# A change to a kernel

A Trainium2 kernel in raw Bass. Each change is traced through the code before it is run; then its result is given, and at the end why.

## The inputs

From the reference program:

~~~python
kernel_name = 'mk_early_fusion_d1_tok_img768_r4_7f7ecd'
~~~

The reference program's inputs, by name, type and shape:

~~~text
x: float32 [16, 3, 224, 224]
txt: float32 [16, 512, 192]
L0_tok_W: float32 [192, 768]
L0_tok_b: float32 [192]
L0_attn_W_in: float32 [192, 902]
L0_attn_conv_w: float32 [512, 4]
L0_attn_conv_b: float32 [512]
L0_attn_dt_bias: float32 [6]
L0_attn_A_log: float32 [6]
L0_attn_D: float32 [6]
L0_attn_norm_w: float32 [384]
L0_attn_W_out: float32 [384, 192]
L0_ffn_Ws: float32 [192, 9]
L0_ffn_bs: float32 [9]
L0_ffn_W1: float32 [9, 192, 768]
L0_ffn_b1: float32 [9, 768]
L0_ffn_W2: float32 [9, 768, 192]
L0_ffn_b2: float32 [9, 192]
~~~

## The kernel

This version passes the check below. Parts that the changes do not touch are left out, as marked.

~~~python
import numpy as np
from contextlib import ExitStack
import concourse.bass as bass
from concourse import mybir
TIMES = 16
N_PATCH = 196
N_TEXT = 512
POSITIONS = N_PATCH + N_TEXT
D = 192
DK0 = 128
DK1 = D - DK0
P = 128
POS_TILE = P // TIMES
GT = 3
GROUPS = -(-POSITIONS // (POS_TILE * GT))
TILES = GROUPS * GT
TOKENS = POSITIONS * TIMES
TEXT_TILES = N_TEXT // POS_TILE
ROWS = TILES * P
# ... lines 20 to 24 left out
EXPERTS = 9
D_FF = 768
FCH = D_FF // P
SLOT = 2 * P
# ... lines 29 to 35 stand in the diff
PK = 2 * D
E_ROWS = DK1 + 2
HOT = 10
SLOTS_AT_ONCE = 6
SLOTS_AHEAD = 4
UNITS = 3
class Group:
    def __init__(self, j, r, cycle=2, text=False):
        self.j, self.r, self.cycle, self.text = j, r, cycle, text
        self.par = r % 2
    @property
    def n(self):
        return self.j * self.cycle + self.r
    def shift(self, d):
        q = self.r + d
        return Group(self.j + q // self.cycle, q % self.cycle, self.cycle, self.text)
def at_least(eng, sem, value):
    if isinstance(value, int) and value <= 0:
        return
    eng.wait_ge(sem, value)
def settle(eng, always):
    eng.sem_inc(always, 1)
class Chain:
    def __init__(self, eng, sem, n, per):
        self.eng, self.sem, self.n, self.per, self.k = eng, sem, n, per, 0
# ... lines 61 to 65 left out
    def link(self, ins):
        self.step(ins)
        self.sync()
    def done(self):
        assert self.k == self.per, (self.k, self.per)
def build_kernel(nc, x, txt, tok_W, tok_b, W_in, conv_w, conv_b, dt_bias, A_log, D_skip, norm_w, W_out,
                 Ws, bs, W1, b1, W2, b2, out):
    f32, bf16, f16, i32 = mybir.dt.float32, mybir.dt.bfloat16, mybir.dt.float16, mybir.dt.int32
    ALU, ACT, AX = mybir.AluOpType, mybir.ActivationFunctionType, mybir.AxisListType
    h_rows = nc.dram_tensor("h_rows", (ROWS, D), f32).ap()
    ffn_rows = nc.dram_tensor("ffn_rows", (ROWS, ROW_W), f32).ap()
# ... lines 77 to 80 left out
    with ctx:
# ... lines 82 to 85 left out
        def sems(name, n):
            return [sem(f"{name}{i}") for i in range(n)]
# ... lines 88 to 100 left out
        ident_h = sb("ident_h", [P, P], f16)
        magnitude, magnitude_all, bits, scale, inverse = [sb(n, [P, 4]) for n in
# ... lines 103 to 123 left out
        W1A, W1B, W1D, W1E = [w_h[:, i * E1W:(i + 1) * E1W].rearrange("p (e f) -> p e f", e=EXPERTS) for i in range(4)]
        W2hi, W2lo = [w_h[:, 4 * E1W + i * E2W:4 * E1W + (i + 1) * E2W].rearrange("p (e c d) -> p e c d", e=EXPERTS, c=FCH)
# ... lines 126 to 132 left out
        RB = 2 * 3 * 14
        ET = N_PATCH // 2
# ... lines 135 to 138 left out
        zeros = w_all[:, o + 4 * D:o + 6 * D]
# ... lines 140 to 149 left out
        arena = sb("arena", [P, ARENA])
# ... lines 151 to 154 left out
        class Area:
            def __init__(self, at=0):
                self.at = at
            def take(self, size, parts=P):
                a = arena[0:parts, self.at:self.at + size]
                self.at += size
                assert self.at <= ARENA, self.at
                return a
# ... lines 163 to 175 left out
        rows = [k3(r, ROW_W) for r in rows_flat]
        rows_h = [k3(r.bitcast(f16), 2 * ROW_W) for r in rows_flat]
        n32 = k3(ar.take(GT * D), D)
# ... lines 179 to 194 left out
        neg1, shift1, neg2, shift2 = [ar.take(GT) for _ in range(4)]
        st2 = ar.take(GT * 6)
        mv2 = ar.take(GT * 2)
        var2 = ar.take(GT)
        rs2 = ar.take(GT)
        ssq = ar.take(GT)
        ms = ar.take(GT)
        rsy = ar.take(GT)
        SH = GT * HEADS
        dtv, nabs, u_, den, rec, s_, w_, ser, relu, dts = [ar.take(SH) for _ in range(10)]
        A_causal = ar.take(HEADS * TIMES)
        lmax, rsum, rrec = [ar.take(GT) for _ in range(3)]
        ld_, le_, cand = [ar.take(GT * EXPERTS) for _ in range(3)]
        co = Area()
# ... lines 209 to 226 stand in the diff
        no_add = rt.take(OWN * TILES)
        to_slot = rt.take(OWN * TILES).rearrange("p (e k) -> p e k", e=OWN)
        iota_q = rt.take(P // 2).bitcast(bf16)
        iota_i16 = rt.take((SLOT_TILES + 1) // 2).bitcast(bf16)[:, 0:SLOT_TILES]
        iota_i = rt.take(SLOT_TILES)
        row_p1 = rt.take(1)
        seg0, count, before, total_e, tiles_e, tile_end, slot0 = [rt.take(OWN) for _ in range(7)]
        slot, is_pad, is_common = [rt.take(TILES) for _ in range(3)]
        slot_q, slot_i = [rt.take(TILES // 2).bitcast(bf16) for _ in range(2)]
        SL = SLOT_TILES
        at_q = [rt.take(HOT * P // 2).bitcast(bf16).rearrange("p (k q) -> p k q", q=P) for _ in range(2)]
        at_i = [rt.take(HOT * SL).bitcast(bf16).rearrange("p (k t i) -> p k t i", t=2, i=SL) for _ in range(2)]
        sums, = [rt.take(2 * SL)]
        row_f, empty, time_f, past = rt.take(SL), rt.take(SL), rt.take(SL), rt.take(SLOTS * OWN).rearrange("p (i e) -> p i e", e=OWN)
        expert_f = rt.take(SLOTS)
        ints = [rt.take(TILES).bitcast(i32) for _ in range(3)]
# ... lines 243 to 248 stand in the diff
        ld_w = sem("ld_w")
        ld_pw = sem("ld_pw")
# ... lines 251 to 263 left out
        ld_pix = sems("ld_pix", 2)
        pad_zeroed = sem("pad_zeroed")
# ... lines 266 to 280 left out
        ld_res = sems("ld_res", 2)
# ... lines 282 to 311 left out
        h2_done = sem("h2_done")
# ... lines 313 to 324 left out
        st_rows = sems("st_rows", 2)
        st_cols = sems("st_cols", 2)
        c_ready = sem("c_ready")
        e_ready = sem("e_ready")
        ld_cols = sems("ld_cols", 2)
        ld_rows = sems("ld_rows", 2)
        c1_mm = sem("c1_mm")
        c_gelu = sem("c_gelu")
        c_hi_done = sem("c_hi_done")
        c_lo_done = sem("c_lo_done")
        c2_mm = sem("c2_mm")
        c_w_done = sem("c_w_done")
        c_bias = sem("c_bias")
        base_done = sem("base_done")
        st_base = sems("st_base", 2)
        st_out = sems("st_out", 2)
# ... lines 341 to 344 left out
        hot_p = sem("hot_p")
        hot_mm = sem("hot_mm")
# ... lines 347 to 352 stand in the diff
        fx_mm = sem("fx_mm")
        fx_ev = sem("fx_ev")
        hid_mm = sem("hid_mm")
        gelu_done = sem("gelu_done")
        hi_done = sem("hi_done")
        lo_done = sem("lo_done")
        two_mm = sem("two_mm")
        mix_done = sem("mix_done")
# ... lines 361 to 382 left out
        O_BANK, O_COL = (1, 1, 0), (0, D, 0)
# ... lines 384 to 387 left out
        def valid(group, total=GROUPS):
            n = group.n
            return not isinstance(n, int) or 0 <= n < total
# ... lines 391 to 397 stand in the diff
            with eng.Fori(loop0 // cycle, loop1 // cycle) as j:
                for r in range(cycle):
                    step(Group(j, r, cycle))
            for n in range(loop1, last):
                step(Group(n // cycle, n % cycle, cycle))
        def patch_pipeline(eng, step, besides=None):
# ... lines 404 to 409 left out
            return n // 2 - 2 if isinstance(n, int) and 4 <= n < SPLIT_END and n % 2 == 0 else None
        def low_of(group):
# ... lines 412 to 423 stand in the diff
            return 2 if isinstance(group.n, int) and group.n == GROUPS - 1 else GT
        def loop_ended(eng):
            for r in range(2):
                eng.wait_ge(st_rows[r], 16 * (GROUPS // 2))
                eng.wait_ge(st_cols[r], 16 * (GROUPS // 2))
            eng.wait_ge(lg_mm, GROUPS)
# ... lines 430 to 439 stand in the diff
            g = G_m[:, k, :].rearrange("p (n j) -> p n j", j=TIMES).unsqueeze(1).to_broadcast([P, HEADS, POS_TILE, TIMES])
            d = decay.rearrange("p (k h j) -> p k h j", k=GT, h=HEADS)[:, k].unsqueeze(2).to_broadcast([P, HEADS, POS_TILE, TIMES])
            return eng.tensor_tensor(M_all[:, k].rearrange("p h (n j) -> p h n j", j=TIMES), g, d, ALU.mult)
        @block.sync
        def _(sp):
# ... lines 445 to 447 left out
            def load_pix(group):
                for u in range(2):
                    row0 = group.n * RB
                    if not isinstance(row0, int):
                        row0 = sp.snap(row0)
                    at_least(sp, pix_cut, group.n * 2 + u - 1)
                    sp.dma_start(pix[u], x_blocks[bass.ds(row0, RB), u * HALF:(u + 1) * HALF]).then_inc(ld_pix[u], 16)
            def load_stage(e):
                one = lambda ap: ap[bass.ds(e, 1)].rearrange("a p f -> p (a f)") if len(ap.shape) == 3 else ap[bass.ds(e, 1)]
                sp.dma_start(stage[:, 0:D_FF], one(W1[:, 0:DK0, :])).then_inc(ld_stage, 16)
                for i in range(2):
                    sp.dma_start(stage[i * DK1:(i + 1) * DK1, D_FF:2 * D_FF], one(W1[:, DK0:D, :])).then_inc(ld_stage, 16)
                sp.dma_start(stage[:, 2 * D_FF:STAGE].rearrange("p (a c d) -> p a c d", a=1, d=D),
                             W2.rearrange("e (c p) d -> p e c d", p=P)[:, bass.ds(e, 1)]).then_inc(ld_stage, 16)
            load_pix(Group(0, 1))
            def patch_step(s):
# ... lines 464 to 466 left out
                if valid(prv, 8):
                    for b in range(2):
# ... lines 469 to 472 left out
                        sp.dma_start(emb_rows[:, bass.ds(entry, 1)], hp[b].unsqueeze(1)).then_inc(st_emb[b], 16)
# ... lines 474 to 476 left out
            def load_tokens(dst, group, done):
                text = isinstance(group.n, int) and group.n * GT < TEXT_TILES or not isinstance(group.n, int) and group.text
                for k in range(GT):
                    tile = group.n * GT + k
                    if text and (not isinstance(tile, int) or tile < TEXT_TILES):
                        n0 = tile * POS_TILE
                        if not isinstance(n0, int):
                            n0 = sp.snap(n0)
                        sp.dma_start(dst[:, k, :], txt[:, bass.ds(n0, POS_TILE), :].rearrange("b n d -> n b d")).then_inc(done, 16)
                    else:
                        row0 = tile * P
                        if not isinstance(row0, int):
                            row0 = sp.snap(row0)
                        sp.dma_start(dst[:, k, :], h_rows[bass.ds(row0, P), :]).then_inc(done, 16)
            def load_h(group):
                at_least(sp, x32_done, group.n - 1)
# ... lines 493 to 505 stand in the diff
                    row0 = sp.snap(row0)
                at_least(sp, t3_ev, 3 * (group.n + 1))
                sp.dma_start(n_cols[bass.ds(row0, P), :], n_turned).then_inc(st_cols[group.par], 16)
            def step(group):
                if valid(group.shift(-3)):
# ... lines 511 to 540 left out
            sp.wait_ge(pad_zeroed, 32)
            sp.wait_ge(st_emb[0], 16 * 8)
            sp.wait_ge(st_emb[1], 16 * 8)
            def load_cols(group):
                row0 = group.n * P
                if not isinstance(row0, int):
                    row0 = sp.snap(row0)
                at_least(sp, c1_mm, 3 * (group.n - 1))
                sp.dma_start(c_cols[group.par].rearrange("p a t -> p (a t)"), n_cols[bass.ds(row0, P), :]).then_inc(ld_cols[group.par], 16)
                sp.dma_start(c_E[group.par][0:DK1, :], n_cols[bass.ds(row0, DK1), 2 * GT * P:3 * GT * P]).then_inc(ld_cols[group.par], 16)
            def row_block(group):
                row0 = group.n * (GT * P)
                if not isinstance(row0, int):
                    row0 = sp.snap(row0)
                n = tiles_of(group)
                return ffn_rows[bass.ds(row0, n * P), :].rearrange("(k p) d -> p k d", p=P), c_rows[group.par][:, 0:n]
            def load_c_rows(group):
# ... lines 558 to 568 stand in the diff
                    n0 = tile * POS_TILE + (N_PATCH if tile < TEXT_TILES else -N_TEXT)
                    n = POS_TILE if tile < TEXT_TILES else min(POS_TILE, N_PATCH - n0)
                    sp.dma_start(out[:, n0:n0 + n, :].rearrange("b n d -> n b d"),
                                 c_rows[group.par][0:n * TIMES, k, 0:D]).then_inc(st_out[group.par], 16)
            def common_step(group):
                nxt, prv = group.shift(1), group.shift(-1)
                if group.n < 0:
                    load_cols(nxt)
                    load_cols(group.shift(2))
                if valid(prv):
                    store_base(prv)
                    store_out(prv)
                if group.n >= 0 and valid(group.shift(2)):
                    load_cols(group.shift(2))
                if valid(nxt):
                    load_c_rows(nxt)
            for n in range(SPLIT_END, GROUPS):
                step(Group(n // 2, n % 2))
            for r in range(2):
                sp.wait_ge(st_rows[r], 16 * 2)
# ... lines 589 to 600 left out
            for n in range(SLOTS):
# ... lines 602 to 604 left out
                sp.dma_start(b2_row[t.r], b2_rows[bass.ds(e, 1), :].to_broadcast([P, D])).then_inc(f_bias[t.r], 16)
            for k in range(2):
                for r in range(2):
                    sp.wait_ge(f_out[k][r], 16 * ((SLOTS - r + 1) // 2))
        @block.gpsimd
        def _(pool):
            pool.memset(zeros, 0.0).then_inc(prep_g, 1)
# ... lines 612 to 617 left out
            pool.memset(minus_half[:, :], -0.5).then_inc(prep_g, 1)
            pool.wait_ge(prep_g, 6)
# ... lines 620 to 626 stand in the diff
                               pattern=[[-1, P]], channel_multiplier=1).then_inc(prep_g, 1)
            pool.affine_select(out=causal[:, :], in_=causal[:, :], compare_op=ALU.is_ge, fill=0.0, base=0,
                               pattern=[[1, P]], channel_multiplier=-1).then_inc(prep_g, 1)
            pool.wait_ge(prep_g, 9)
            pool.affine_select(out=later[:, :], in_=later[:, :], compare_op=ALU.is_ge, fill=0.0, base=TIMES - 1,
# ... lines 632 to 638 left out
            for dst, rows_ in ((Wa, W_in[0:DK0, :]), (Wb[0:DK1], W_in[DK0:D, :]), (Wb[DK1:P], W_in[DK0:D, :])):
                pool.dma_start(dst[:, 0:768], rows_[:, 0:768]).then_inc(ld_w, 16)
                pool.dma_start(dst[:, PROJ:IN_W], rows_[:, 768:896]).then_inc(ld_w, 16)
                pool.dma_start(dst[:, 768:PROJ], rows_[:, 896:902]).then_inc(ld_w, 16)
# ... lines 643 to 657 left out
            def power(src, dst, sem_, group, scale, ready, count, times=1.0):
# ... lines 659 to 661 left out
                neg, shift, mean = {id(rs1): (neg1, shift1, mv1), id(rs2): (neg2, shift2, mv2), id(rsy): (None, None, None)}[id(dst)]
# ... lines 663 to 674 left out
            def step(group):
                nxt, prv, pp, p3, after = group.shift(1), group.shift(-1), group.shift(-2), group.shift(-3), group.shift(2)
# ... lines 677 to 711 left out
            pool.iota(iota_q, [[1, P]], base=0, channel_multiplier=0, allow_small_or_imprecise_dtypes=True).then_inc(rt_g, 1)
            pool.iota(iota_i, [[1, SL]], base=0, channel_multiplier=0, allow_small_or_imprecise_dtypes=True).then_inc(rt_g, 1)
            pool.iota(iota_i16, [[1, SL]], base=0, channel_multiplier=0, allow_small_or_imprecise_dtypes=True).then_inc(rt_g, 1)
            pool.iota(row_p1, [[1, 1]], base=1, channel_multiplier=1, allow_small_or_imprecise_dtypes=True).then_inc(rt_g, 1)
# ... lines 716 to 719 left out
            for j in range(TILES // HOT):
                hot, k0 = at_i[j % 2], j * HOT
                pool.wait_ge(hot_i, j + 1)
                pool.tensor_tensor(hot[:, :, 0, :], hot[:, :, 1, :], iota_i16[:, k0:k0 + HOT].unsqueeze(2).to_broadcast([P, HOT, SL]), ALU.mult).then_inc(hot_k, 1)
# ... lines 724 to 733 stand in the diff
                    i = 2 * t.n + k
# ... lines 735 to 740 stand in the diff
                    pool.wait_ge(mix_done, i + 1)
                    pool.indirect_dma_start(out_rows, bass.IndirectOffsetOnAxis(ap=out_ids[:, i:i + 1], axis=0),
                                            mixed[t.par][k], None,
                                            bounds_check=TOKENS - 1, oob_is_err=False).then_inc(f_out[k][t.par], 16)
            def slot_step(t):
                if slot_valid(t.shift(SLOTS_AHEAD)):
                    gather(t.shift(SLOTS_AHEAD))
                if slot_valid(t.shift(-1)):
                    scatter(t.shift(-1))
            slot_pipeline(slot_step)
        @block.scalar
        def _(act):
# ... lines 753 to 758 left out
            def bias_rows():
                act.wait_ge(bias_v, 2)
                for r in range(2):
                    act.dma_start(WiE[DK1 + r:DK1 + r + 1, :], in_bias_h[:, r, :]).then_inc(ld_bias, 16)
# ... lines 763 to 772 left out
            def step(group):
                nxt, prv, pp, p3 = group.shift(1), group.shift(-1), group.shift(-2), group.shift(-3)
# ... lines 775 to 804 left out
                def move_split(AC, DD, E, sem_):
                    act.activation(AC, ps[:, 0, 0:384].bitcast(f16).rearrange("p (a k t) -> p a k t", a=2, k=GT), ACT.Copy).then_inc(sem_, 1)
                    src = ps[:, 1, 0:192].bitcast(f16).rearrange("p (k t) -> p k t", k=GT)
                    act.activation(DD, src, ACT.Copy).then_inc(sem_, 1)
                    act.activation(E[0:DK1], src[0:DK1], ACT.Copy).then_inc(sem_, 1)
# ... lines 810 to 814 left out
                tanh(1)
                if valid(p3):
# ... lines 817 to 823 stand in the diff
                if valid(nxt):
                    at_least(act, ln1_p, 4 * (nxt.n + 1))
# ... lines 826 to 833 left out
                if valid(group):
# ... lines 835 to 839 left out
                    act.activation(u_, nabs, ACT.Exp, scale=-1.0).then_inc(u_done, 1)
# ... lines 841 to 863 left out
                if valid(p3):
                    at_least(act, lg_read, p3.n + 1)
                    act.activation(le_, ld_, ACT.Exp, scale=inv_logit[:, 0:1]).then_inc(sm_exp, 1)
# ... lines 867 to 869 left out
                if e is not None:
                    act.activation(W2hi[:, e].rearrange("p c d -> p (c d)"), stage[:, 2 * D_FF:STAGE], ACT.Identity, scale=scale[:, 3:4]).then_inc(cv_hi, 1)
            pipeline(act, step, loop0=SPLIT_END, last=FIRST_LAST)
            def common_step(group):
                if valid(group):
                    w = tiles_of(group) * P
                    for i in range(GT):
                        b = c_pair(group, i)
                        if isinstance(group.n, int) and group.n == 0 and i == 0:
                            act.wait_ge(y2_done, GT * GROUPS)
                            act.wait_ge(G_mm, GROUPS)
                        at_least(act, c1_mm, GT * group.n + i + 1)
                        at_least(act, c_lo_done, GT * group.n + i - 1)
                        act.activation(c_g32[b][:, :, 0:w], ps[:, C_BANK[b]:C_BANK[b] + 2, 0:w], ACT.Gelu, scale=inv_h[:, 0:1]).then_inc(c_gelu, 1)
                        at_least(act, c_gelu, GT * group.n + i + 1)
# ... lines 885 to 895 stand in the diff
                        at_least(act, two_mm, 2 * (t.n - 1))
                        act.activation(g_hi[t.par][:, 2 * i:2 * i + 2, :], g32[i].rearrange("p (c t) -> p c t", c=2), ACT.Identity,
                                       scale=g_scale[:, 0:1]).then_inc(hi_done, 1)
            slot_pipeline(slot_step)
        @block.vector
        def _(dve):
# ... lines 902 to 912 left out
                dve.tensor_copy(*pix_move(group, u, 2, *WP_BANKS[2])).then_inc(pix_ev_v, 1)
            ch = Chain(dve, prep_v, 0, 0)
# ... lines 915 to 920 stand in the diff
            dve.wait_ge(prep_pe, 1)
            for n, bank in enumerate((0, 7, 4)):
# ... lines 923 to 970 left out
            def round_up(src_a, src_b, bias, bias_hl, by, out_):
                A, B, DD, E = out_
                sc.step(dve.tensor_scalar(A[:, :], src_a, by, None, ALU.mult))
                sc.step(dve.tensor_scalar(DD[:, :], src_b, by, None, ALU.mult))
            def rest_a(src_a, src_b, bias, bias_hl, by, out_):
                A, B, DD, E = out_
                sc.link(dve.tensor_scalar(bias_hl[0], bias, by[0:1], None, ALU.mult))
                sc.step(dve.scalar_tensor_tensor(B[:, :], src_a, by, A[:, :], ALU.mult, ALU.subtract))
            def rest_b(src_a, src_b, bias, bias_hl, by, out_):
                A, B, DD, E = out_
# ... lines 981 to 1010 left out
            def statistics(ch, st, mv, src):
                for k in range(GT):
                    ch.step(dve.bn_stats(st[:, 6 * k:6 * k + 6], src[:, k]))
                ch.sync()
                settle(dve, settled_v)
                for k in range(GT):
                    ch.step(dve.bn_aggr(mv[:, 2 * k:2 * k + 2], st[:, 6 * k:6 * k + 6]))
                ch.done()
# ... lines 1019 to 1064 left out
            def step(group):
                nxt, prv, pp, p3 = group.shift(1), group.shift(-1), group.shift(-2), group.shift(-3)
# ... lines 1067 to 1118 left out
                if ln_on:
# ... lines 1120 to 1122 left out
                    statistics(c1, st1, mv1, h_in[after.par])
                if valid(pp):
                    at_least(dve, rsy_c, 2 * (pp.n + 1))
# ... lines 1126 to 1140 stand in the diff
                if dt_on:
                    at_least(dve, u_done, group.n + 1)
                    cd.step(dve.tensor_scalar(den, u_, 2.0, None, ALU.add))
# ... lines 1144 to 1278 left out
            def name_rows():
                dve.wait_ge(hot_mm, TILES // HOT)
                rc.link(dve.tensor_copy(sums, ps[:, HOT_BANK, 0:2 * SL]))
                rc.link(dve.tensor_scalar(empty, sums[:, SL:2 * SL], 0.5, float(ROWS), ALU.is_lt, ALU.mult))
# ... lines 1283 to 1288 stand in the diff
                rc.link(dve.tensor_copy(row_f, row_tmp))
            def name_places():
                rc.step(dve.tensor_scalar(empty, row_f, N_TEXT - 0.5, -float(POSITIONS), ALU.is_gt, ALU.mult))
                rc.link(dve.tensor_scalar(sums[:, 0:SL], row_f, POSITIONS - 0.5, float(POSITIONS), ALU.is_gt, ALU.mult))
                rc.link(dve.scalar_tensor_tensor(empty, empty, float(N_PATCH), sums[:, 0:SL], ALU.add, ALU.add))
                rc.link(dve.tensor_tensor(row_f, row_f, empty, ALU.add))
                rc.link(dve.scalar_tensor_tensor(row_f, time_f, float(POSITIONS), row_f, ALU.mult, ALU.add))
                dve.tensor_copy(out_ids, row_f).then_inc(rt_done, 1)
# ... lines 1297 to 1321 left out
            def common_step(group):
                prv = group.shift(-1)
                def low_half(i):
                    if not valid(group):
                        return
                    b, w = c_pair(group, i), tiles_of(group) * P
                    at_least(dve, c_hi_done, GT * group.n + i + 1)
                    at_least(dve, c2_mm, GT * (group.n - 1))
                    dve.scalar_tensor_tensor(c_lo[group.par][:, 2 * i:2 * i + 2, 0:w], c_g32[b][:, :, 0:w], g_scale[:, 0:1],
                                             c_hi[group.par][:, 2 * i:2 * i + 2, 0:w], ALU.mult, ALU.subtract).then_inc(c_lo_done, 1)
                def add_common(k):
                    if not valid(prv) or k >= tiles_of(prv):
                        return
                    at_least(dve, c2_mm, GT * prv.n + k + 1)
                    at_least(dve, c_bias, GT * prv.n + k + 1)
                    dve.scalar_tensor_tensor(c_rows[prv.par][:, k, 0:D], ps[:, C_OUT[c_pair(prv, k)], 0:D], c_w[prv.par][:, k:k + 1],
                                             c_rows[prv.par][:, k, 0:D], ALU.mult, ALU.add).then_inc(base_done, 1)
                def add_bias():
                    if not valid(prv):
                        return
                    at_least(dve, c_w_done, 2 * (prv.n + 1))
                    for k in range(tiles_of(prv)):
                        dve.scalar_tensor_tensor(c_rows[prv.par][:, k, 0:D], b2_common[:, :], c_w[prv.par][:, k:k + 1],
                                                 c_rows[prv.par][:, k, 0:D], ALU.mult, ALU.add).then_inc(c_bias, 1)
                if valid(prv):
                    n = tiles_of(prv)
                    at_least(dve, ld_rows[prv.par], 16 * (prv.j + 1))
                    at_least(dve, base_done, GT * (prv.n - 1))
                    at_least(dve, st_base[prv.par], 16 * prv.j)
                    w_now = weights[:, bass.ds(prv.n * GT, n)]
                    w_route = c_rows[prv.par][:, 0:n, D:D + 1].rearrange("p k a -> p (k a)")
                    dve.tensor_scalar(c_w[prv.par][:, 0:n], w_now, neg_inv_out[:, 0:1], inv_out[:, 0:1], ALU.mult, ALU.add).then_inc(c_w_done, 1)
                    dve.tensor_scalar(w_route, w_now, inv_out[:, 0:1], None, ALU.mult).then_inc(c_w_done, 1)
                low_half(0)
                add_bias()
                low_half(1)
                add_common(0)
                add_common(1)
                low_half(2)
                route_step(group)
                add_common(2)
            drain_and_common(dve, step, common_step)
            def slot_step(t):
                nxt, prv = t.shift(1), t.shift(-1)
                def low_half(i):
                    if not slot_valid(t):
                        return
                    dve.wait_ge(hi_done, UNITS * t.n + i + 1)
                    at_least(dve, two_mm, 2 * (t.n - 1))
                    cs = slice(2 * i, 2 * i + 2)
                    dve.scalar_tensor_tensor(g_lo[t.par][:, cs, :], g32[i].rearrange("p (c t) -> p c t", c=2), g_scale[:, 0:1],
                                             g_hi[t.par][:, cs, :], ALU.mult, ALU.subtract).then_inc(lo_done, 1)
                low_half(0)
                low_half(1)
# ... lines 1376 to 1398 stand in the diff
            pe.wait_ge(prep_g, 3)
            pe.wait_ge(ld_pw, 16)
            pw = patch_W.rearrange("p a (i q c) -> p a i q c", i=2, c=3)
            for c, bank in enumerate((0, 7, 4)):
# ... lines 1403 to 1410 left out
            def patch_step(s):
# ... lines 1412 to 1430 left out
                if valid(prv, 8):
                    at_least(pe, pix_ev_a, 2 * (prv.n + 1))
                    at_least(pe, pix_ev_v, 2 * (prv.n + 1))
                    for b in range(2):
# ... lines 1435 to 1439 left out
                        for f in range(2):
                            for m in range(6):
                                c, u = m // 2, m % 2
                                col = (b * 3 + c) * N_PATCH + f * ET
# ... lines 1444 to 1451 left out
            def step(group, between=None):
                nxt, prv, pp, p3 = group.shift(1), group.shift(-1), group.shift(-2), group.shift(-3)
                par = group.par
                def split_T(src, sem_):
                    AC, DD = ps[:, 0, :].bitcast(f16), ps[:, 1, :].bitcast(f16)
# ... lines 1457 to 1600 left out
            def common_step(group, only=None):
                prv = group.shift(-1)
                def first_layer(i):
# ... lines 1604 to 1606 left out
                    T, E = c_cols[group.par], c_E[group.par]
# ... lines 1608 to 1620 left out
                def second_layer(k):
# ... lines 1622 to 1628 left out
                    for c in range(FCH):
                        hi, lo = c_hi[prv.par][:, c, k * P:(k + 1) * P], c_lo[prv.par][:, c, k * P:(k + 1) * P]
# ... lines 1631 to 1647 left out
            pe.wait_ge(c_ready, 1)
            step(Group(FIRST_LAST // 2, FIRST_LAST % 2), lambda: common_step(Group(0, 0), 0))
# ... lines 1650 to 1698 stand in the diff
        'L0_ffn_b1', 'L0_ffn_W2', 'L0_ffn_b2']
_OUTS = [((TIMES, POSITIONS, D), 'float32')]
# ... lines 1701 to 1717 left out
~~~

## The check

Each version is built for the chip and then run in the instruction-level simulator with its race detector on. The run must end, and the outputs must be finite and agree with the reference within bounds. A version can fail by a data race, a semaphore race, a deadlock, NaN or inf, wrong values, a read of memory that it has not written, or a refusal by the build. The simulator fills memory that was never written with NaN and refuses most reads of bytes that still belong to an earlier tile.

## Change 1, to the kernel above

~~~diff
--- before.py
+++ after.py
@@ -29,7 +29,8 @@
 OWN = EXPERTS - 1
 SLOTS = (TOKENS + OWN * (SLOT - 1)) // SLOT
 SLOT_TILES = SLOTS * (SLOT // P)
-ROW_W = 2 * D + 1
+HALF_W = D + 1
+ROW_W = 2 * HALF_W
 EPS = 1e-5
 LOG1P_TERMS = 7
 X_SCALE = 2.0 ** 10
@@ -209,18 +210,29 @@
         c_cols = [co.take(3 * GT * P // 2).bitcast(f16).rearrange("p (a t) -> p a t", a=3) for _ in range(2)]
         c_E = [co.take(GT * P // 2).bitcast(f16) for _ in range(2)]
         c_rows = [k3(co.take(GT * (D + 1)), D + 1) for _ in range(2)]
+        CO_G32 = co.at
         c_g32 = [co.take(2 * GT * P).rearrange("p (a t) -> p a t", a=2) for _ in range(2)]
+        CO_HI = co.at
+        CO_LO = CO_HI + 2 * (FCH * GT * P // 2)
         c_hi, c_lo = [[co.take(FCH * GT * P // 2).bitcast(f16).rearrange("p (c t) -> p c t", c=FCH) for _ in range(2)] for _ in range(2)]
         c_w = [co.take(GT) for _ in range(2)]
-        ex = Area()
+        ex = Area(co.at)
         tok_row = [[ex.take(ROW_W) for _ in range(2)] for _ in range(SLOTS_AT_ONCE)]
         tok_h = [[t.bitcast(f16) for t in pair_] for pair_ in tok_row]
-        fT = [ex.take(3 * SLOT // 2).bitcast(f16).rearrange("p (i t) -> p i t", i=3) for _ in range(2)]
-        g32 = [ex.take(2 * SLOT) for _ in range(UNITS)]
-        g_hi, g_lo = [[ex.take(FCH * SLOT // 2).bitcast(f16).rearrange("p (c t) -> p c t", c=FCH) for _ in range(2)] for _ in range(2)]
-        mixed = [[ex.take(D) for _ in range(2)] for _ in range(2)]
         b2_row = [ex.take(D) for _ in range(SLOTS_AT_ONCE)]
-        rt = Area(max(co.at, ex.at))
+        turned = lambda ap: ap.bitcast(f16).rearrange("p (i t) -> p i t", i=3)
+        halves = lambda ap: ap.bitcast(f16).rearrange("p (c t) -> p c t", c=FCH)
+        TURNED, HALVES = 3 * SLOT // 2, FCH * SLOT // 2
+        first_free, hi_free, late, last_free = Area(CO_G32), Area(CO_LO), Area(CO_HI + FCH * GT * P // 2 - 384), Area(CO_LO + HALVES)
+        fT = [None, turned(first_free.take(TURNED))]
+        g32 = [first_free.take(2 * SLOT) for _ in range(UNITS)]
+        assert first_free.at <= late.at
+        g_hi, g_lo = [halves(hi_free.take(HALVES)), None], [halves(late.take(HALVES)), None]
+        g_hi[1], g_lo[1] = halves(late.take(HALVES)), halves(last_free.take(HALVES))
+        mixed = [[last_free.take(D) for _ in range(2)] for _ in range(2)]
+        assert late.at <= CO_LO and last_free.at <= co.at
+        rt = Area(ex.at)
+        fT[0] = turned(rt.take(TURNED))
         fE = [rt.take(SLOT // 2).bitcast(f16) for _ in range(2)]
         onehot = rt.take(OWN * TILES).rearrange("p (e k) -> p e k", e=OWN)
         running = rt.take(OWN * TILES)
@@ -243,6 +255,8 @@
         cnt_i = rt.take(OWN).bitcast(i32)
         row_ids = rt.take(SL).bitcast(i32)
         row_tmp = rt.take(SL).bitcast(i32)
+        half_f = rt.take(2 * SLOTS_AHEAD)
+        half_ids = [rt.take(2 * SLOTS_AHEAD).bitcast(i32) for _ in range(2)]
         out_ids = rt.take(SL).bitcast(i32)
         expert_ids = rt.take(SLOTS).bitcast(i32)
         ps = ctx.enter_context(nc.psum_tensor("ps", [P, 8, 512], f32))
@@ -347,6 +361,7 @@
         rt_count = sem("rt_count")
         rt_done = sem("rt_done")
         f_rows = sems("f_rows", SLOTS_AT_ONCE)
+        f_base = sems("f_base", SLOTS_AHEAD)
         f_bias = sems("f_bias", SLOTS_AT_ONCE)
         bias_added = sem("bias_added")
         f_out = [sems(f"f_out{k}_", 2) for k in range(2)]
@@ -391,7 +406,7 @@
         LOOP0, LOOP1 = 8, 28
         SPLIT_END = 2 * EXPERTS + 4
         C_LOOP0, C_LOOP1 = 22, 28
-        HID_BANK = (0, 1, 2, 3, 7)
+        HID_BANK = (0, 7, 1, 2, 3)
         def pipeline(eng, step, first=-1, loop0=LOOP0, loop1=LOOP1, last=GROUPS + 3, cycle=2):
             for n in range(first, loop0):
                 step(Group(n // cycle, n % cycle, cycle))
@@ -412,12 +427,13 @@
             n = group.n
             return n // 2 - 2 if isinstance(n, int) and 4 <= n < SPLIT_END and n % 2 == 1 else None
         FIRST_LAST = GROUPS + 1
+        COMMON_LAST = GROUPS - 1
         def drain_and_common(eng, step, common, ended=None):
             step(Group(FIRST_LAST // 2, FIRST_LAST % 2))
             step(Group((FIRST_LAST + 1) // 2, (FIRST_LAST + 1) % 2))
             if ended:
                 ended(eng)
-            pipeline(eng, common, 0, C_LOOP0, C_LOOP1, GROUPS + 1)
+            pipeline(eng, common, 0, C_LOOP0, C_LOOP1, COMMON_LAST)
         def lg_bank(group):
             return 0 if isinstance(group.n, int) and group.n > FIRST_LAST else LG_BANK
         def tiles_of(group):
@@ -430,10 +446,12 @@
         def c_pair(group, i):
             return (GT * group.par + i) % 2
         def slot_pipeline(step):
-            for n in range(-1 - SLOTS_AHEAD, SLOTS + 2):
+            for n in range(0, SLOTS + 2):
                 step(Group(n // SLOTS_AT_ONCE, n % SLOTS_AT_ONCE, SLOTS_AT_ONCE))
         def slot_valid(group):
             return 0 <= group.n < SLOTS
+        def fx_bank(t):
+            return 1 if t.n == 0 else 4
         def hid_bank(t, i):
             return HID_BANK[(UNITS * t.n + i) % len(HID_BANK)]
         def form_M(eng, k):
@@ -493,13 +511,13 @@
                 load_tokens(h_in[group.par], group, ld_h[group.par])
             def load_res(group):
                 at_least(sp, st_rows[group.par], 16 * group.j)
-                load_tokens(rows[group.par][:, :, D:2 * D], group, ld_res[group.par])
+                load_tokens(rows[group.par][:, :, HALF_W:HALF_W + D], group, ld_res[group.par])
             def store_rows(group):
                 row0 = group.n * (GT * P)
                 if not isinstance(row0, int):
                     row0 = sp.snap(row0)
                 at_least(sp, nlo_done, group.n + 1)
-                sp.dma_start(ffn_rows[bass.ds(row0, GT * P), 0:2 * D].rearrange("(k p) d -> p k d", p=P), rows[group.par][:, :, 0:2 * D]).then_inc(st_rows[group.par], 16)
+                sp.dma_start(ffn_rows[bass.ds(row0, GT * P), 0:ROW_W].rearrange("(k p) d -> p k d", p=P), rows[group.par][:, :, 0:ROW_W]).then_inc(st_rows[group.par], 16)
             def store_cols(group):
                 row0 = group.n * P
                 if not isinstance(row0, int):
@@ -558,11 +576,11 @@
                 dram, rows_ = row_block(group)
                 at_least(sp, st_base[group.par], 16 * group.j)
                 at_least(sp, st_out[group.par], 16 * GT * group.j)
-                sp.dma_start(rows_[:, :, 0:D], dram[:, :, D:2 * D]).then_inc(ld_rows[group.par], 16)
+                sp.dma_start(rows_[:, :, 0:D], dram[:, :, HALF_W:HALF_W + D]).then_inc(ld_rows[group.par], 16)
             def store_base(group):
                 dram, rows_ = row_block(group)
                 at_least(sp, base_done, GT * group.n + tiles_of(group))
-                sp.dma_start(dram[:, :, D:ROW_W], rows_).then_inc(st_base[group.par], 16)
+                sp.dma_start(dram[:, :, HALF_W:ROW_W], rows_).then_inc(st_base[group.par], 16)
             def store_out(group):
                 for k in range(tiles_of(group)):
                     tile = group.n * GT + k
@@ -620,7 +638,7 @@
             pool.tensor_copy(ident_h[:, :], ident[:, :]).then_inc(prep_g, 1)
             pool.dma_start(h_rows[TOKENS:ROWS, :].rearrange("(p a) d -> p (a d)", p=96),
                            zeros[0:96, :]).then_inc(pad_zeroed, 16)
-            pool.dma_start(ffn_rows[ROWS - P:ROWS, D:ROW_W], zeros[:, 0:D + 1]).then_inc(pad_zeroed, 16)
+            pool.dma_start(ffn_rows[ROWS - P:ROWS, HALF_W:ROW_W], zeros[:, 0:HALF_W]).then_inc(pad_zeroed, 16)
             blocks = [[-TIMES, POS_TILE], [0, TIMES]]
             up_blocks = [[TIMES, POS_TILE], [0, TIMES]]
             pool.affine_select(out=later[:, :], in_=later[:, :], compare_op=ALU.is_gt, fill=0.0, base=0,
@@ -724,10 +742,13 @@
                 pool.wait_ge(hot_k, j + 1)
                 pool.tensor_scalar(hot[:, :, 1, :], hot[:, :, 1, :], row_p1, None, ALU.mult).then_inc(hot_p, 1)
             pool.wait_ge(rt_done, 1)
-            pool.wait_ge(st_base[0], 16 * (GROUPS // 2))
-            pool.wait_ge(st_base[1], 16 * (GROUPS // 2))
-            pool.wait_ge(st_out[0], 16 * GT * (GROUPS // 2))
-            pool.wait_ge(st_out[1], 16 * (GT * (GROUPS // 2) - 1))
+            half_rows = ffn_rows.rearrange("r (h w) -> (r h) w", h=2)
+            def fetch(t, h, done):
+                for k in range(2):
+                    i = 2 * t.n + k
+                    pool.indirect_dma_start(tok_row[t.r][k][:, h * HALF_W:(h + 1) * HALF_W], None, half_rows,
+                                            bass.IndirectOffsetOnAxis(ap=half_ids[h][:, i:i + 1], axis=0),
+                                            bounds_check=2 * ROWS - 1, oob_is_err=False).then_inc(done, 16)
             def gather(t):
                 at_least(pool, mix_done, 2 * (t.n - SLOTS_AT_ONCE + 1))
                 for k in range(2):
@@ -735,6 +756,14 @@
                     pool.indirect_dma_start(tok_row[t.r][k], None, ffn_rows,
                                             bass.IndirectOffsetOnAxis(ap=row_ids[:, i:i + 1], axis=0),
                                             bounds_check=ROWS - 1, oob_is_err=False).then_inc(f_rows[t.r], 16)
+            for n in range(SLOTS_AHEAD):
+                fetch(Group(0, n, SLOTS_AT_ONCE), 0, f_rows[n])
+            pool.wait_ge(st_base[0], 16 * (GROUPS // 2))
+            pool.wait_ge(st_base[1], 16 * (GROUPS // 2))
+            pool.wait_ge(st_out[0], 16 * GT * (GROUPS // 2))
+            pool.wait_ge(st_out[1], 16 * (GT * (GROUPS // 2) - 1))
+            for n in range(SLOTS_AHEAD):
+                fetch(Group(0, n, SLOTS_AT_ONCE), 1, f_base[n])
             def scatter(t):
                 for k in range(2):
                     i = 2 * t.n + k
@@ -817,7 +846,7 @@
                     at_least(act, ln2_p, 4 * (p3.n + 1))
                     at_least(act, nlo_done, p3.n)
                     for k in range(GT):
-                        last = act.activation(n32[:, k, :], rows[p3.par][:, k, D:2 * D], ACT.Identity, scale=rs2[:, k:k + 1], bias=shift2[:, k:k + 1])
+                        last = act.activation(n32[:, k, :], rows[p3.par][:, k, HALF_W:HALF_W + D], ACT.Identity, scale=rs2[:, k:k + 1], bias=shift2[:, k:k + 1])
                     last.then_inc(n32_done, 1)
                     at_least(act, n32_done, p3.n + 1)
                     act.activation(rows_h[p3.par][:, :, 0:D], n32, ACT.Copy).then_inc(nhi_done, 1)
@@ -885,11 +914,14 @@
                         at_least(act, c2_mm, GT * (group.n - 1))
                         act.activation(c_hi[group.par][:, 2 * i:2 * i + 2, 0:w], c_g32[b][:, :, 0:w], ACT.Identity, scale=g_scale[:, 0:1]).then_inc(c_hi_done, 1)
             drain_and_common(act, step, common_step)
+            common_step(Group(COMMON_LAST // 2, COMMON_LAST % 2))
             def slot_step(t):
                 if slot_valid(t):
                     for i in range(UNITS):
                         u = UNITS * t.n + i
                         act.wait_ge(hid_mm, u + 1)
+                        if u == 0:
+                            act.wait_ge(c_lo_done, GT * GROUPS)
                         at_least(act, lo_done, u - UNITS + 1)
                         act.activation(g32[i], ps[:, hid_bank(t, i), :], ACT.Gelu, scale=inv_h[:, 0:1]).then_inc(gelu_done, 1)
                         act.wait_ge(gelu_done, u + 1)
@@ -915,6 +947,9 @@
             mx = Chain(dve, mx_v, 0, 0)
             sc = Chain(dve, sc_v, 0, 0)
             dve.memset(ones[:, :], 1.0)
+            for r in range(2):
+                dve.memset(rows[r][:, :, D:HALF_W], 0.0)
+                dve.memset(rows[r][:, :, ROW_W - 1:ROW_W], 0.0)
             dve.memset(xE[DK1:E_ROWS], X_SCALE)
             dve.memset(nE[DK1:E_ROWS], X_SCALE).then_inc(prep_x, 1)
             cut(Group(0, 0))
@@ -1126,15 +1161,15 @@
                     at_least(dve, ld_res[pp.par], 16 * GT * (pp.j + 1))
                     for k in range(GT):
                         at_least(dve, o_mm, 3 * pp.n + max(k + 1, 2))
-                        dve.scalar_tensor_tensor(rows[pp.par][:, k, D:2 * D], ps[:, O_BANK[k], O_COL[k]:O_COL[k] + D], rsy[:, k:k + 1],
-                                                 rows[pp.par][:, k, D:2 * D], ALU.mult, ALU.add).then_inc(h2_done, 1)
+                        dve.scalar_tensor_tensor(rows[pp.par][:, k, HALF_W:HALF_W + D], ps[:, O_BANK[k], O_COL[k]:O_COL[k] + D], rsy[:, k:k + 1],
+                                                 rows[pp.par][:, k, HALF_W:HALF_W + D], ALU.mult, ALU.add).then_inc(h2_done, 1)
                 y_first(0)
                 y_second(0)
                 if valid(pp):
                     c2 = Chain(dve, ln2_c, pp.n, 6)
                     at_least(dve, ln2_p, 4 * pp.n)
                     at_least(dve, h2_done, 3 * (pp.n + 1))
-                    statistics(c2, st2, mv2, rows[pp.par][:, :, D:2 * D])
+                    statistics(c2, st2, mv2, rows[pp.par][:, :, HALF_W:HALF_W + D])
                 if e is not None:
                     dve.scalar_tensor_tensor(W1E[0:DK1, e, :], stage[0:DK1, D_FF:2 * D_FF], scale[0:DK1, 2:3], W1D[0:DK1, e, :], ALU.mult, ALU.subtract)
                 silu(2)
@@ -1283,6 +1318,10 @@
                 rc.link(dve.scalar_tensor_tensor(row_f, sums[:, 0:SL], float(P), sums[:, SL:2 * SL], ALU.mult, ALU.add))
                 rc.link(dve.scalar_tensor_tensor(row_f, row_f, -1.0, empty, ALU.add, ALU.add))
                 rc.link(dve.tensor_copy(row_ids, row_f))
+                rc.link(dve.tensor_scalar(half_f, row_f[:, 0:2 * SLOTS_AHEAD], 2.0, None, ALU.mult))
+                rc.link(dve.tensor_copy(half_ids[0], half_f))
+                rc.link(dve.tensor_scalar(half_f, half_f, 1.0, None, ALU.add))
+                rc.link(dve.tensor_copy(half_ids[1], half_f))
                 rc.link(dve.tensor_scalar(row_tmp, row_ids, TIMES - 1, None, ALU.bitwise_and))
                 rc.link(dve.tensor_copy(time_f, row_tmp))
                 rc.link(dve.tensor_scalar(row_tmp, row_ids, 4, None, ALU.logical_shift_right))
@@ -1376,23 +1415,28 @@
                 if slot_valid(nxt):
                     dve.wait_ge(fx_mm, nxt.n + 1)
                     at_least(dve, hid_mm, UNITS * (nxt.n - 1))
-                    fx = ps[:, 4, 0:3 * SLOT // 2].bitcast(f16).rearrange("p (i t) -> p i t", i=3)
+                    fx = ps[:, fx_bank(nxt), 0:3 * SLOT // 2].bitcast(f16).rearrange("p (i t) -> p i t", i=3)
                     dve.tensor_copy(fT[nxt.par], fx)
                     dve.tensor_copy(fE[nxt.par][0:DK1, :], fx[0:DK1, 2]).then_inc(fx_ev, 1)
                 if slot_valid(prv):
                     dve.wait_ge(f_rows[prv.r], 32 * (prv.j + 1))
+                    if prv.n < SLOTS_AHEAD:
+                        dve.wait_ge(f_base[prv.n], 32)
                     dve.wait_ge(f_bias[prv.r], 16 * (prv.j + 1))
                     for k in range(2):
-                        base = tok_row[prv.r][k][:, D:2 * D]
-                        dve.scalar_tensor_tensor(base, b2_row[prv.r], tok_row[prv.r][k][:, 2 * D:ROW_W], base, ALU.mult, ALU.add).then_inc(bias_added, 1)
+                        base = tok_row[prv.r][k][:, HALF_W:HALF_W + D]
+                        dve.scalar_tensor_tensor(base, b2_row[prv.r], tok_row[prv.r][k][:, HALF_W + D:ROW_W], base, ALU.mult, ALU.add).then_inc(bias_added, 1)
                 low_half(2)
                 if slot_valid(prv):
                     for k in range(2):
                         dve.wait_ge(two_mm, 2 * prv.n + k + 1)
                         dve.wait_ge(bias_added, 2 * prv.n + k + 1)
                         at_least(dve, f_out[k][prv.par], 16 * (prv.n // 2))
-                        dve.scalar_tensor_tensor(mixed[prv.par][k], ps[:, 5 + k, 0:D], tok_row[prv.r][k][:, 2 * D:ROW_W],
-                                                 tok_row[prv.r][k][:, D:2 * D], ALU.mult, ALU.add).then_inc(mix_done, 1)
+                        dve.scalar_tensor_tensor(mixed[prv.par][k], ps[:, 5 + k, 0:D], tok_row[prv.r][k][:, HALF_W + D:ROW_W],
+                                                 tok_row[prv.r][k][:, HALF_W:HALF_W + D], ALU.mult, ALU.add).then_inc(mix_done, 1)
+            slot_step(Group(-1, SLOTS_AT_ONCE - 1, SLOTS_AT_ONCE))
+            common_step(Group(COMMON_LAST // 2, COMMON_LAST % 2))
+            common_step(Group(GROUPS // 2, GROUPS % 2))
             slot_pipeline(slot_step)
         @block.tensor
         def _(pe):
@@ -1650,49 +1694,68 @@
             common_step(Group(0, 0), 1)
             step(Group((FIRST_LAST + 1) // 2, (FIRST_LAST + 1) % 2))
             common_step(Group(0, 0), 2)
-            pipeline(pe, common_step, 1, C_LOOP0, C_LOOP1, GROUPS + 1)
+            pipeline(pe, common_step, 1, C_LOOP0, C_LOOP1, COMMON_LAST)
             pe.wait_ge(rt_done, 1)
             pe.wait_ge(e_ready, 1)
             def load_expert(t):
                 return pe.value_load(expert_ids[0:1, bass.ds(t.n, 1)], min_val=1, max_val=EXPERTS - 1)
             expert_of = [None, None]
+            def hidden(t, units):
+                if not slot_valid(t):
+                    return
+                if units[0] == 0:
+                    expert_of[t.par] = load_expert(t)
+                    pe.wait_ge(fx_ev, t.n + 1)
+                e = expert_of[t.par]
+                T, E = fT[t.par], fE[t.par][0:E_ROWS, :]
+                for i in units:
+                    at_least(pe, gelu_done, UNITS * t.n + i + 1 - len(HID_BANK))
+                    if t.n == 0 and i == 1:
+                        pe.wait_ge(c_gelu, GT * GROUPS)
+                    if t.n == 1 and i == 0:
+                        pe.wait_ge(base_done, GT * GROUPS - 1)
+                    for a in range(2):
+                        c = 2 * i + a
+                        o = ps[:, hid_bank(t, i), a * SLOT:(a + 1) * SLOT]
+                        for m, (W, n, r) in enumerate(((W1A, P, T[:, 0]), (W1A, P, T[:, 1]), (W1B, P, T[:, 0]), (W1D, P, T[:, 2]), (W1E, E_ROWS, E))):
+                            last = nc.tensor.matmul(o, W[0:n, bass.ds(e, 1), c * P:(c + 1) * P], r, start=m == 0, stop=m == 4)
+                    last.then_inc(hid_mm, 1)
+            def turn_rows(t):
+                if not slot_valid(t):
+                    return
+                pe.wait_ge(f_rows[t.r], 32 * (t.j + 1))
+                at_least(pe, fx_ev, t.n)
+                fx = ps[:, fx_bank(t), 0:3 * SLOT // 2].bitcast(f16)
+                for k in range(2):
+                    for i, col in enumerate((0, D + DK1, DK0)):
+                        last = nc.tensor.transpose(fx[:, i * SLOT + k * P:i * SLOT + (k + 1) * P], tok_h[t.r][k][:, col:col + P], ident_h[:, :])
+                last.then_inc(fx_mm, 1)
+            def result(t):
+                if not slot_valid(t):
+                    return
+                ep = expert_of[t.par]
+                at_least(pe, hi_done, UNITS * (t.n + 1))
+                at_least(pe, lo_done, UNITS * (t.n + 1))
+                at_least(pe, mix_done, 2 * t.n)
+                wc = lambda W, c: W[:, bass.ds(ep, 1), c, :]
+                for c in range(FCH):
+                    for k in range(2):
+                        hi, lo = [g[t.par][:, c, k * P:(k + 1) * P] for g in (g_hi, g_lo)]
+                        o = ps[:, 5 + k, 0:D]
+                        nc.tensor.matmul(o, hi, wc(W2hi, c), start=c == 0, stop=False)
+                        nc.tensor.matmul(o, lo, wc(W2hi, c), start=False, stop=False)
+                        last = nc.tensor.matmul(o, hi, wc(W2lo, c), start=False, stop=c == FCH - 1)
+                        if c == FCH - 1:
+                            last.then_inc(two_mm, 1)
             def slot_step(t):
-                nxt, prv = t.shift(1), t.shift(-1)
-                if slot_valid(t):
-                    e = expert_of[t.par] = load_expert(t)
-                    pe.wait_ge(fx_ev, t.n + 1)
-                    T, E = fT[t.par], fE[t.par][0:E_ROWS, :]
-                    for i in range(UNITS):
-                        at_least(pe, gelu_done, UNITS * t.n + i + 1 - len(HID_BANK))
-                        for a in range(2):
-                            c = 2 * i + a
-                            o = ps[:, hid_bank(t, i), a * SLOT:(a + 1) * SLOT]
-                            for m, (W, n, r) in enumerate(((W1A, P, T[:, 0]), (W1A, P, T[:, 1]), (W1B, P, T[:, 0]), (W1D, P, T[:, 2]), (W1E, E_ROWS, E))):
-                                last = nc.tensor.matmul(o, W[0:n, bass.ds(e, 1), c * P:(c + 1) * P], r, start=m == 0, stop=m == 4)
-                        last.then_inc(hid_mm, 1)
-                if slot_valid(nxt):
-                    pe.wait_ge(f_rows[nxt.r], 32 * (nxt.j + 1))
-                    at_least(pe, fx_ev, nxt.n)
-                    fx = ps[:, 4, 0:3 * SLOT // 2].bitcast(f16)
-                    for k in range(2):
-                        for i, col in enumerate((0, D + DK1, DK0)):
-                            last = nc.tensor.transpose(fx[:, i * SLOT + k * P:i * SLOT + (k + 1) * P], tok_h[nxt.r][k][:, col:col + P], ident_h[:, :])
-                    last.then_inc(fx_mm, 1)
-                if slot_valid(prv):
-                    ep = expert_of[prv.par]
-                    at_least(pe, hi_done, UNITS * (prv.n + 1))
-                    at_least(pe, lo_done, UNITS * (prv.n + 1))
-                    at_least(pe, mix_done, 2 * prv.n)
-                    wc = lambda W, c: W[:, bass.ds(ep, 1), c, :]
-                    for c in range(FCH):
-                        for k in range(2):
-                            hi, lo = [g[prv.par][:, c, k * P:(k + 1) * P] for g in (g_hi, g_lo)]
-                            o = ps[:, 5 + k, 0:D]
-                            nc.tensor.matmul(o, hi, wc(W2hi, c), start=c == 0, stop=False)
-                            nc.tensor.matmul(o, lo, wc(W2hi, c), start=False, stop=False)
-                            last = nc.tensor.matmul(o, hi, wc(W2lo, c), start=False, stop=c == FCH - 1)
-                            if c == FCH - 1:
-                                last.then_inc(two_mm, 1)
+                hidden(t, (2,) if t.n == 0 else (0, 1, 2))
+                turn_rows(t.shift(1))
+                result(t.shift(-1))
+            first_slot = Group(0, 0, SLOTS_AT_ONCE)
+            turn_rows(first_slot)
+            common_step(Group(COMMON_LAST // 2, COMMON_LAST % 2))
+            hidden(first_slot, (0, 1))
+            common_step(Group(GROUPS // 2, GROUPS % 2))
             slot_pipeline(slot_step)
 _INS = ['x', 'txt', 'L0_tok_W', 'L0_tok_b', 'L0_attn_W_in', 'L0_attn_conv_w', 'L0_attn_conv_b', 'L0_attn_dt_bias',
         'L0_attn_A_log', 'L0_attn_D', 'L0_attn_norm_w', 'L0_attn_W_out', 'L0_ffn_Ws', 'L0_ffn_bs', 'L0_ffn_W1',
~~~

### Trace

1. The hunks in order.
- `ROW_W` goes from 385 to 386, as two halves of `HALF_W` = 193.
- The slot buffers move. `tok_row` and `b2_row` follow `co`; `fT[1]`, `g32`, `g_hi`, `g_lo` and `mixed` now lie over `c_g32`, `c_hi` and `c_lo`; `fT[0]` joins `rt`.
- New `half_f`, `half_ids` and semaphores `f_base[4]`.
- `HID_BANK` is reordered, and `fx_bank` gives bank 1 to slot 0. `COMMON_LAST` = 29, and the slot loop starts at 0.
- SP, ACT and DVE columns `D:2*D` become `HALF_W:HALF_W+D`. `store_rows` writes all 386 columns.
- Pool replaces gathers 0..3 by `fetch` of half 0, the old waits, then `fetch` of half 1.
- ACT gets common 29 apart and a `c_lo_done` wait. DVE gets pad memsets, half ids, an `f_base` wait, and slot step -1 before common 29 and 30.
- PE splits slot work into `hidden`, `turn_rows` and `result`, interleaved with common 29 and 30.

2. Constants: POSITIONS 708, GROUPS 30, TILES 90, ROWS 11520, SLOTS 52, SL 104. Group 29 has 2 tiles, so `base_done` ends at 29*3+2 = 89, the value of `pe.wait_ge(base_done, GT * GROUPS - 1)`. `c_gelu` and `c_lo_done` end at 90, as waited.

3. Row layout. fp32 columns 0:192 hold the f16 pair, 192 the pad, 193:385 the residual, 385 the weight. `turn_rows` reads f16 columns 0:128, 256:384 and 128:256, all in fp32 0:192. `c_rows` is 193 wide and goes to `HALF_W:ROW_W`, also 193. Shapes agree.
Who writes the pad before a store? The DVE memsets of `rows[r]` at D:HALF_W and at ROW_W-1 do, early in DVE's stream. `load_res` and the `h2` write touch only 193:385, so both zeros persist. The printed lines do not show any patch buffer over `rows`; the definitions are left out.

4. Does the new zero weight spoil the stored weight? `store_base` writes 193:386 afterwards for real tiles. Tile 89 is not stored there, and its weight stays 0 from both `zeros` and the pad memset. Its residual columns were already covered by both the zero DMA and `store_rows` before. No change in value.

5. Half ids. `row_ids` comes from `row_f`; empty entries are 0-1+11520 = 11519. `half_f` = 23038, then 23039, within `2 * ROWS - 1` = 23039, exact in fp32. Eight columns serve i = 2n+k for n = 0..3. The links order the in-place add against the copy into `half_ids[0]`, and `rt_done` comes on a later DVE instruction. The `row_f` read precedes its rewrite at the end of `name_rows`. Closed.

6. Fetch against stores. Half 0 reads DRAM columns 0:193 while `store_base` of late groups writes 193:386: the bytes are disjoint. Half 1 follows all four `st_base`/`st_out` waits. The left half was last written by `store_rows`; the waits that stand between those stores and pool's routing part are left out, though `loop_ended` waits `st_rows` in full. A detector that took an indirect read as the whole tensor would object, but the actual addresses do not meet.

7. Counts on `f_rows`. Two half-0 fetches give 32 for n = 0..3, which meets `32 * (j + 1)` with j = 0. Slots 4 on use full gathers: pool step 0 gathers slot 4. Slot 6 refills `tok_row[0]` after `mix_done` >= 2. DVE additionally waits `f_base[prv.n]` >= 32 for the first four before reading the right half. Different semaphores serve the two fetches, so neither fills the other's count.

8. Addresses in fp32 words. `co`: c_cols and c_E to 1536, c_rows to 2694 (CO_G32), c_g32 to 4230 (CO_HI), c_hi[0] to 5382, c_hi[1] to 6534 (CO_LO), c_lo[0] to 7686, c_lo[1] to 8838, c_w to 8844.
New: fT[1] 2694:3078; g32 3078:4614; g_lo[0] 4998:5766; g_hi[1] 5766:6534; g_hi[0] 6534:7302; g_lo[1] 7302:8070; mixed 8070:8838. The asserts hold: 4614 <= 4998, 6534 <= 6534, 8838 <= 8844. `ex` runs to 14628. `rt` ends about 3120 words higher; ARENA is left out, so that total cannot be formed.

9. Aliases, first slot. ACT writes g32[0] over c_g32 after `c_lo_done` >= 90, so DVE's last reads are over. g_hi[0] lies in c_lo[0], whose last reader is PE `second_layer` for group 28 in common 29, before `hidden(first_slot, (0, 1))`. The Trainium skill (TensorE) says matmuls complete in program order, so `hid_mm` >= 1 covers it.
g32[2] reaches c_hi[0] up to 4614; it waits `hid_mm` >= 3, later still. fT[1] is written by DVE in slot step 0, after its `c_hi_done` waits proved ACT finished with c_g32.

10. Is g_lo[0] written over c_hi[1] too early? DVE `low_half(1)` writes 5254:5510, and c_hi[1] begins at 5382. Group 29's second layer is issued after hidden units 0 and 1, so `hi_done` >= 2 does not cover it. But DVE ran common 30 first, and its `add_common(1)` waited `c2_mm` >= 3*29+2 = 89, the last second-layer matmul. Closed by that wait. g_hi[1] needs `hid_mm` >= 4, which follows PE's common 30. g_lo[1] and mixed are DVE writes after common 30. Closed.

11. Banks. Units u = 0..5 take 0, 7, 1, 2, 3, 0. fx of slot 0 takes bank 1; unit 2 writes bank 1 after `fx_ev` >= 1. Bank 7 waits for all common gelus; banks 2 and 3 wait `base_done` >= 89. `result` of slot 0 (banks 5, 6) comes after that wait. Bank 4 for slot 1 comes after the `c_gelu` wait in PE order. C_BANK, C_OUT and HOT_BANK are left out; the waits suit pairs 4-5 and 6-7 with outputs 2 and 3. Unit 5 reuses bank 0 after `gelu_done` >= 1.

12. Deadlock at the seam. PE: common 28, `rt_done`, turn 0, common 29, hidden 0 (two units), common 30. DVE: common 28, fx 0, common 29, common 30. Pool fetches half 0 on `rt_done` alone, so `f_rows[0]` reaches 32 and `fx_mm` reaches 1 without DVE's common 29.
ACT's gelus of common 29 need `c1_mm` from PE common 29 and `c_lo_done` 88 from DVE common 29. In between, DVE's `add_common` needs `c2_mm` 85 and 86, which PE gives in common 29. Then `c_gelu` = 90 releases unit 1, PE goes to common 30, and DVE's waits of 88 and 89 are met. ACT slot 0 waits for nothing behind it. No cycle.
One condition is unseen: `rt_done` must come from a route step at n <= 28, with its hot matmuls in PE common steps up to 28. `route_step` is left out.

13. Slot bookkeeping. Group(-1, 5, 6) has n = -1 and its shift(1) is Group(0, 0), so `nxt` is slot 0. `hidden` at slot 0 with `(2,)` keeps `expert_of[0]`; slot 1 writes `expert_of[1]`. `fT[0]` for slot 2 waits `hid_mm` >= 3. ACT has 0..28 in the pipeline plus 29, and its old step 30 was empty.

14. Weighing. No printed line shows a fault. The riskiest access is g_lo[0] over c_hi[1], closed by `at_least(dve, c2_mm, GT * prv.n + k + 1)` in common 30. The remaining doubt is in the arena size, the group at which routing ends, the bank constants, and how the detector views the early half fetch. The forecast is a pass.

Verdict before the run: it passes the check (chance of passing: 77 in 100).

### Result

The version passed the check.

## Why change 1 passed

A near version failed with a data race:

~~~text
RaceCondition: Single-core race (core 0)
WRITE(arena) without proper synchronization with prior op READ(arena) which is DVE instruction #2041, but this WRITE is only synchronized with DVE instructions through #2039.
[cut]
~~~

From that version to this one:

~~~diff
--- before.py
+++ after.py
@@ -518,5 +518,5 @@
                     row0 = sp.snap(row0)
                 at_least(sp, nlo_done, group.n + 1)
-                sp.dma_start(ffn_rows[bass.ds(row0, GT * P), 0:HALF_W + D].rearrange("(k p) d -> p k d", p=P), rows[group.par][:, :, 0:HALF_W + D]).then_inc(st_rows[group.par], 16)
+                sp.dma_start(ffn_rows[bass.ds(row0, GT * P), 0:ROW_W].rearrange("(k p) d -> p k d", p=P), rows[group.par][:, :, 0:ROW_W]).then_inc(st_rows[group.par], 16)
             def store_cols(group):
                 row0 = group.n * P
@@ -921,4 +921,6 @@
                         u = UNITS * t.n + i
                         act.wait_ge(hid_mm, u + 1)
+                        if u == 0:
+                            act.wait_ge(c_lo_done, GT * GROUPS)
                         at_least(act, lo_done, u - UNITS + 1)
                         act.activation(g32[i], ps[:, hid_bank(t, i), :], ACT.Gelu, scale=inv_h[:, 0:1]).then_inc(gelu_done, 1)
@@ -948,4 +950,5 @@
             for r in range(2):
                 dve.memset(rows[r][:, :, D:HALF_W], 0.0)
+                dve.memset(rows[r][:, :, ROW_W - 1:ROW_W], 0.0)
             dve.memset(xE[DK1:E_ROWS], X_SCALE)
             dve.memset(nE[DK1:E_ROWS], X_SCALE).then_inc(prep_x, 1)
~~~

The tight spot is the reuse of `c_g32` by the slot buffers. `g32[0]` occupies words 3078 to 3590 of the arena. That range crosses the parts that DVE's `low_half(1)` and `low_half(2)` of group 29 read: 3078 to 3334 in `c_g32[0]`, and 3462 to 3718 in `c_g32[1]`.

ACT's own last wait in that group is `c_lo_done` >= 3*29+2-1 = 88, which covers only `low_half(0)`. PE issues `hidden(first_slot, (0, 1))` before common 30, so `hid_mm` >= 1 does not show that read 90 is over. Whether it shows read 89 depends on the waits in `second_layer`, which are left out. The added `act.wait_ge(c_lo_done, GT * GROUPS)` waits for 90, the last count.

The near version lacks exactly that wait. Its message reports a WRITE(arena) ordered with DVE only through #2039, while the read is #2041. Likely this is the first Gelu into `g32[0]` against the `low_half(2)` read, since the message names no buffer. The wider store and the memset of `ROW_W - 1` add no ordering for such a write.

The rule comes from the message: a write must be ordered after every earlier read of the bytes. The write of `g_lo[0]` over `c_hi[1]` holds through `at_least(dve, c2_mm, GT * prv.n + k + 1)`, which reaches 89 in DVE's common 30, before `g_lo[0]` is written.

The trace in hindsight. The forecast was right. Step 9 decided it, with "ACT writes g32[0] over c_g32 after `c_lo_done` >= 90"; the near run shows that this line was needed. Step 14 instead called `g_lo[0]` over `c_hi[1]` the riskiest access. That overlap and its wait of 89 are real, but the near run broke elsewhere.

The recounted ends 8838, 8844 and 14628, and the growth of 3120 words, agree.

Steps 3, 6, 8, 11 and 12 leaned on left-out lines or on an unknown of the detector: what else lies over `rows`, the store waits before the fetch, `ARENA`, `C_BANK` and `C_OUT`, and `route_step`. The pass settles for this build that the arena fits, that routing ends in time, and that the detector accepts the early half fetch. The chip is not run.

To carry over. When a later phase's buffers are laid over an earlier phase's and the phases are interleaved, compare the last count each reading engine reaches with the count the first overwriting engine has actually waited for; here 88 was not 90.
